# A change to a kernel

A Trainium2 kernel in Tile for eight cores. Each change is traced through the code before it is run; then its result is given, and at the end why.

## The inputs

From the reference program:

~~~python
kernel_name = 'mk_cond_seq_d2_seqx_r2_972a48'
~~~

The reference program's inputs, by name, type and shape, before any split over the cores:

~~~text
x: bfloat16 [8, 512, 512]
cond_256: bfloat16 [8, 128]
L0_cond_attn_gamma_w: bfloat16 [512, 128]
L0_cond_attn_beta_w: bfloat16 [512, 128]
L0_cond_W_q: bfloat16 [512, 512]
L0_cond_W_k: bfloat16 [512, 512]
L0_cond_W_v: bfloat16 [512, 512]
L0_cond_W_o: bfloat16 [512, 512]
L0_cond_attn_alpha_w: bfloat16 [512, 128]
L0_cond_ffn_gamma_w: bfloat16 [512, 128]
L0_cond_ffn_beta_w: bfloat16 [512, 128]
L0_cond_gate_w: bfloat16 [2048, 512]
L0_cond_hidden_w: bfloat16 [2048, 512]
L0_cond_out_w: bfloat16 [512, 2048]
L0_cond_out_b: bfloat16 [512]
L0_cond_ffn_alpha_w: bfloat16 [512, 128]
L1_cond_norm_w: bfloat16 [512, 128]
L1_cond_up_w: bfloat16 [4096, 512]
L1_cond_down_w: bfloat16 [512, 2048]
~~~

## The kernel

This version passes the check below.

~~~python
from concourse import mybir
import concourse.bass as bass
from concourse.masks import make_identity
AF = mybir.ActivationFunctionType
ALU = mybir.AluOpType
AX = mybir.AxisListType
ET = mybir.EngineType
BF = mybir.dt.bfloat16
F16 = mybir.dt.float16
F32 = mybir.dt.float32
def input_shard_spec():
    return {
        "x": (("core_a", "core_b", "hbm"), None, None),
        "cond_256": (("core_a", "core_b", "hbm"), None),
    }
def kernel(tc, ins, outs):
    nc = tc.nc
    P = 128
    SC = float((16 / 512) ** 0.5)
    x = ins["x"]
    cond = ins["cond_256"]
    out = outs[0]
    from contextlib import ExitStack
    with ExitStack() as es:
        wp = es.enter_context(tc.sbuf_pool(name="wp", bufs=1))
        sp = es.enter_context(tc.sbuf_pool(name="sp", bufs=1))
        rp = es.enter_context(tc.sbuf_pool(name="rp", bufs=2))
        pp = es.enter_context(tc.sbuf_pool(name="pp", bufs=3))
        ps_s = es.enter_context(tc.psum_pool(name="ps_s", bufs=3))
        ps_o = es.enter_context(tc.psum_pool(name="ps_o", bufs=1))
        ps_t = es.enter_context(tc.psum_pool(name="ps_t", bufs=1))
        ps_m = es.enter_context(tc.psum_pool(name="ps_m", bufs=3))
        es.enter_context(tc.manual_schedule(engines={ET.SP}))
        xs = sp.tile([P, 4, 512], BF, name="xs")
        tT = sp.tile([P, 1], BF, name="tT")
        nc.scalar.dma_start(out=xs[:], in_=x[0].rearrange("(t p) d -> p t d", p=P))
        nc.scalar.dma_start(out=tT[:], in_=cond.rearrange("b c -> c b"))
        outb = sp.tile([P, 512], BF, name="outb")
        modw = {}
        def load_mod(key):
            t = sp.tile([P, 512], BF, tag="modw", bufs=4, name="mw_" + key)
            nc.sync.dma_start_transpose(out=t[:].rearrange("p (a r) -> p a r", a=1), in_=ins[key][:, :])
            modw[key] = t
        load_mod("L0_cond_attn_gamma_w")
        load_mod("L0_cond_attn_beta_w")
        def wtile(key, rows):
            return wp.tile([P, 4, rows], BF, name="w_" + key)
        wA = wp.tile([P, 4, 4, 512], BF, tag="wA", name="wA")
        WqT, WkT, WvT, WoT = (wA[:, i] for i in range(4))
        gT = wtile("gate", 2048)
        hT_w = wtile("hid", 2048)
        upT = wtile("up", 4096)
        outT = wp.tile([P, 16, 512], BF, name="w_out")
        dnT = wp.tile([P, 16, 512], BF, name="w_dn")
        nc.sync.dma_start_transpose(out=WqT, in_=ins["L0_cond_W_q"][:, :])
        nc.sync.dma_start_transpose(out=WkT, in_=ins["L0_cond_W_k"][:, :])
        nc.sync.dma_start_transpose(out=WvT, in_=ins["L0_cond_W_v"][:, :])
        nc.sync.dma_start_transpose(out=WoT, in_=ins["L0_cond_W_o"][:, :])
        load_mod("L0_cond_attn_alpha_w")
        def thunk_rows(dst, key, r0, n):
            def f():
                nc.sync.dma_start_transpose(out=dst[:, :, r0:r0 + n], in_=ins[key][r0:r0 + n, :])
            return f
        def thunk_cols(dst, key, c0, n):
            def f():
                nc.sync.dma_start_transpose(out=dst[:, c0:c0 + n, :], in_=ins[key][:, c0 * 128:(c0 + n) * 128])
            return f
        queue = []
        queue.append(lambda: [load_mod(k) for k in ("L0_cond_ffn_gamma_w", "L0_cond_ffn_beta_w", "L0_cond_ffn_alpha_w", "L1_cond_norm_w")])
        for i in range(4):
            queue.append(thunk_rows(gT, "L0_cond_gate_w", i * 512, 512))
            queue.append(thunk_rows(hT_w, "L0_cond_hidden_w", i * 512, 512))
        for i in range(4):
            queue.append(thunk_cols(outT, "L0_cond_out_w", i * 4, 4))
        for i in range(8):
            queue.append(thunk_rows(upT, "L1_cond_up_w", (i // 2) * 512 + (i % 2) * 2048, 512))
        for i in range(4):
            queue.append(thunk_cols(dnT, "L1_cond_down_w", i * 4, 4))
        def pop(n):
            for _ in range(n):
                if queue:
                    queue.pop(0)()
        ident = sp.tile([P, P], F16, name="ident")
        make_identity(nc, ident[:])
        mhalf = sp.tile([P, 4], F32, name="mhalf")
        nc.gpsimd.memset(mhalf[:], -0.5)
        ones_f = sp.tile([P, P], F32, name="ones_f")
        nc.gpsimd.memset(ones_f[:], 1.0)
        m1536 = sp.tile([P, 1], F32, name="m1536")
        nc.gpsimd.memset(m1536[:], -1536.0)
        trep = sp.tile([P, P], BF, name="trep")
        nc.vector.tensor_scalar(out=trep[:], in0=ones_f[:], scalar1=tT[:, 0:1], scalar2=None, op0=ALU.mult)
        nc.gpsimd.dma_start(out=outb[:], in_=ins["L0_cond_out_b"].rearrange("(a d) -> a d", a=1).broadcast_to([P, 512]))
        cv = sp.tile([P, 20], F32, name="cv")
        def modvec(i, key):
            pc = ps_m.tile([P, 512], F32, tag="mm", name="pc")
            for c in range(4):
                nc.tensor.matmul(pc[:, c:c + 1], lhsT=modw[key][:, c * 128:(c + 1) * 128], rhs=tT[:, 0:1], start=True, stop=True)
            if i == 4:
                nc.vector.tensor_scalar(out=cv[:, 16:20], in0=pc[:, 0:4], scalar1=1.0, scalar2=None, op0=ALU.add)
            else:
                nc.vector.tensor_copy(cv[:, 4 * i:4 * i + 4], pc[:, 0:4])
        def alphavec(key, name):
            a = sp.tile([P, 512], F32, name=name)
            pc = ps_m.tile([P, 512], F32, tag="mm", name="pca")
            nc.tensor.matmul(pc[:], lhsT=trep[:], rhs=modw[key][:], start=True, stop=True)
            nc.scalar.copy(a[:], pc[:])
            return a
        def rstd_of(src, name):
            junk = rp.tile([P, 512], BF, tag="junk", name="junk")
            ss = rp.tile([P, 2], F32, tag="ss", bufs=4, name="ss")
            nc.scalar.activation(out=junk[:], in_=src, func=AF.Square, accum_out=ss[:, 0:1])
            nc.gpsimd.tensor_scalar(out=ss[:, 1:2], in0=ss[:, 0:1], scalar1=1.0 / 512, scalar2=1e-6, op0=ALU.mult, op1=ALU.add)
            rs = rp.tile([P, 1], F32, tag="rs", bufs=4, name="rs")
            nc.gpsimd.tensor_tensor(out=rs[:], in0=ss[:, 1:2], in1=mhalf[:, 0:1], op=ALU.pow)
            return rs
        def norm_T(src_of, tiles, dst, col0, gcol, bcol):
            n = len(tiles)
            for i, t in enumerate(tiles):
                rs = rstd_of(src_of(t), "n")
                xn = rp.tile([P, 512], F16, tag="xn", name="xn")
                nc.vector.tensor_scalar(out=xn[:], in0=src_of(t), scalar1=rs[:, 0:1], scalar2=None, op0=ALU.mult)
                pt = ps_t.tile([P, 4, 128], F16, tag="pt", name="pt")
                for c in range(4):
                    nc.tensor.transpose(out=pt[:, c, :], in_=xn[:, c * 128:(c + 1) * 128], identity=ident[:])
                for c in range(4):
                    o = dst[:, c, col0 + i * 128:col0 + (i + 1) * 128]
                    if bcol is None:
                        nc.scalar.activation(out=o, in_=pt[:, c, :], func=AF.Copy, scale=cv[:, gcol + c:gcol + c + 1])
                    else:
                        nc.scalar.activation(out=o, in_=pt[:, c, :], func=AF.Identity, scale=cv[:, gcol + c:gcol + c + 1], bias=cv[:, bcol + c:bcol + c + 1])
        modvec(0, "L0_cond_attn_gamma_w")
        modvec(1, "L0_cond_attn_beta_w")
        h1T = sp.tile([P, 4, 512], F16, tag="hT", name="h1T")
        norm_T(lambda t: xs[:, t, :], range(4), h1T, 0, 0, 4)
        QT = sp.tile([P, 4, 512], F16, name="QT")
        KT = sp.tile([P, 4, 512], F16, name="KT")
        V = sp.tile([P, 4, 512], F16, tag="V", name="V")
        def proj_q(g):
            p = ps_m.tile([P, 512], F32, tag="mm", name="pq")
            for c in range(4):
                nc.tensor.matmul(p[:], lhsT=WqT[:, c, g * 128:(g + 1) * 128], rhs=h1T[:, c, :], start=c == 0, stop=c == 3)
            nc.scalar.activation(out=QT[:, g, :], in_=p[:], func=AF.Copy, scale=SC)
        def proj_k(g):
            p = ps_m.tile([P, 512], F32, tag="mm", name="pk")
            for c in range(4):
                nc.tensor.matmul(p[:], lhsT=WkT[:, c, g * 128:(g + 1) * 128], rhs=h1T[:, c, :], start=c == 0, stop=c == 3)
            nc.scalar.copy(KT[:, g, :], p[:])
        def proj_v(t):
            p = ps_m.tile([P, 512], F32, tag="mm", name="pv")
            for c in range(4):
                nc.tensor.matmul(p[:], lhsT=h1T[:, c, t * 128:(t + 1) * 128], rhs=WvT[:, c, :], start=c == 0, stop=c == 3)
            nc.vector.tensor_copy(V[:, t, :], p[:])
        x1 = sp.tile([P, 4, 512], F32, name="x1")
        x2 = x1
        h2T = sp.tile([P, 4, 512], F16, name="h2T")
        woF = sp.tile([P, 4, 512], F16, name="woF")
        def attn_group(qt, g, rsum):
            nm = rp.tile([P, 4], F32, tag="nm", bufs=4, name="nm")
            pr = pp.tile([P, 4, 512], F16, tag="pr", name="pr")
            for j in range(4):
                s = ps_s.tile([P, 512], F32, tag="s", name="s")
                nc.tensor.matmul(s[:], lhsT=QT[32 * j:32 * j + 32, g, qt * 128:(qt + 1) * 128], rhs=KT[32 * j:32 * j + 32, g, :], start=True, stop=True)
                nc.vector.tensor_reduce(out=nm[:, j:j + 1], in_=s[:], axis=AX.X, op=ALU.max, negate=True)
                nc.scalar.activation(out=pr[:, j, :], in_=s[:], func=AF.Exp, bias=nm[:, j:j + 1], scale=1.0, accum_out=rsum[:, 4 * g + j:4 * g + j + 1])
            pT = pp.tile([P, 16, 128], F16, tag="pT", name="pT")
            nc.sync.dma_start_transpose(out=pT[:], in_=pr[:].rearrange("p a b -> p (a b)"))
            return pT
        def av_group(po, g, pT):
            for j in range(4):
                h = 4 * g + j
                for kt in range(4):
                    nc.tensor.matmul(po[:, h * 32:(h + 1) * 32], lhsT=pT[:, j * 4 + kt, :], rhs=V[:, kt, h * 32:(h + 1) * 32], start=kt == 0, stop=kt == 3)
        def attn_finish(qt, po, rsum):
            rec = rp.tile([P, 16], F32, tag="rec", name="rec")
            nc.vector.reciprocal(rec[:], rsum[:])
            o = rp.tile([P, 512], F16, tag="xn", name="osb")
            nc.vector.tensor_tensor(out=o[:].rearrange("p (h d) -> p h d", h=16), in0=po[:].rearrange("p (h d) -> p h d", h=16),
                                    in1=rec[:].rearrange("p (h a) -> p h a", a=1).broadcast_to([P, 16, 32]), op=ALU.mult)
            pt = ps_t.tile([P, 4, 128], F16, tag="pt", name="pto")
            for c in range(4):
                nc.tensor.transpose(out=pt[:, c, :], in_=o[:, c * 128:(c + 1) * 128], identity=ident[:])
            oT = rp.tile([P, 4, 128], F16, tag="oT", name="oT")
            nc.scalar.copy(oT[:], pt[:])
            py = ps_m.tile([P, 512], F32, tag="mm", name="py")
            for c in range(4):
                nc.tensor.matmul(py[:], lhsT=oT[:, c, :], rhs=woF[:, c, :], start=c == 0, stop=c == 3)
            nc.vector.tensor_tensor(out=x1[:, qt, :], in0=py[:], in1=xs[:, qt, :], op=ALU.add)
        for g in range(4):
            proj_q(g)
            proj_k(g)
        for t in range(4):
            proj_v(t)
        pop(1)
        for qt in range(4):
            rsum = rp.tile([P, 16], F32, tag="rsum", name="rsum")
            po = ps_o.tile([P, 512], F32, tag="po", name="po")
            for g in range(4):
                pT = attn_group(qt, g, rsum)
                av_group(po, g, pT)
                pop(1 if qt < 3 else 2)
            if qt == 0:
                a_bc = alphavec("L0_cond_attn_alpha_w", "a_bc")
                for c in range(4):
                    nc.gpsimd.tensor_tensor(out=woF[:, c, :], in0=WoT[:, c, :], in1=a_bc[:], op=ALU.mult)
                f_bc = alphavec("L0_cond_ffn_alpha_w", "f_bc")
                modvec(2, "L0_cond_ffn_gamma_w")
                modvec(3, "L0_cond_ffn_beta_w")
                modvec(4, "L1_cond_norm_w")
            attn_finish(qt, po, rsum)
            norm_T(lambda t: x1[:, t, :], [qt], h2T, qt * 128, 8, 12)
        pop(100)
        fb = sp.tile([P, 512], F32, name="fb")
        nc.gpsimd.tensor_tensor(out=fb[:], in0=outb[:], in1=f_bc[:], op=ALU.mult)
        for c in range(16):
            nc.gpsimd.tensor_tensor(out=outT[:, c, :].bitcast(F16), in0=outT[:, c, :], in1=f_bc[:], op=ALU.mult)
        gtall = wp.tile([P, 2, 16, 256], BF, tag="wA", name="gtall")
        def ffn(half):
            t0 = half * 256
            gt = gtall[:, half]
            for fc in range(8):
                pg = ps_m.tile([P, 2, 256], F32, tag="mm", name="pg")
                ph = ps_m.tile([P, 2, 256], F32, tag="mm", name="ph")
                for k in range(2):
                    f = (fc * 2 + k) * 128
                    for c in range(4):
                        nc.tensor.matmul(pg[:, k, :], lhsT=gT[:, c, f:f + 128], rhs=h2T[:, c, t0:t0 + 256], start=c == 0, stop=c == 3)
                sil = rp.tile([P, 2, 256], F32, tag="sil", name="sil")
                nc.scalar.activation(out=sil[:], in_=pg[:], func=AF.Silu)
                for k in range(2):
                    f = (fc * 2 + k) * 128
                    for c in range(4):
                        nc.tensor.matmul(ph[:, k, :], lhsT=hT_w[:, c, f:f + 128], rhs=h2T[:, c, t0:t0 + 256], start=c == 0, stop=c == 3)
                nc.vector.tensor_tensor(out=gt[:, fc * 2:fc * 2 + 2, :], in0=ph[:], in1=sil[:], op=ALU.mult)
            for i in range(2):
                t = half * 2 + i
                xb = rp.tile([P, 512], F32, tag="xb", name="xb")
                nc.gpsimd.tensor_tensor(out=xb[:], in0=x1[:, t, :], in1=fb[:], op=ALU.add)
                py = ps_m.tile([P, 512], F32, tag="mm", name="pf")
                for f in range(16):
                    nc.tensor.matmul(py[:], lhsT=gt[:, f, i * 128:(i + 1) * 128], rhs=outT[:, f, :].bitcast(F16), start=f == 0, stop=f == 15)
                nc.vector.tensor_tensor(out=x2[:, t, :], in0=py[:], in1=xb[:], op=ALU.add)
        ffn(0)
        ffn(1)
        ab = sp.tile([P, 8], F32, name="ab")
        for i in range(8):
            jb = rp.tile([P, 1024], BF, tag="jb", bufs=1, name="jb")
            nc.scalar.activation(out=jb[:], in_=dnT[:, 2 * i:2 * i + 2, :].rearrange("p a b -> p (a b)"), func=AF.Abs, accum_out=ab[:, i:i + 1])
        asum = sp.tile([P, 1], F32, name="asum")
        nc.vector.tensor_reduce(out=asum[:], in_=ab[:], axis=AX.X, op=ALU.add)
        pws = ps_m.tile([P, 512], F32, tag="mm", name="pws")
        nc.tensor.matmul(pws[:, 0:1], lhsT=ones_f[:], rhs=asum[:], start=True, stop=True)
        wm = sp.tile([P, 1], F32, name="wm")
        nc.vector.tensor_scalar(out=wm[:], in0=pws[:, 0:1], scalar1=1.0 / (512 * 2048), scalar2=1e-5, op0=ALU.mult, op1=ALU.max)
        ws = sp.tile([P, 1], F32, name="ws")
        nc.vector.reciprocal(ws[:], wm[:])
        for i in range(8):
            wa = rp.tile([P, 1024], F16, tag="wa", bufs=1, name="wa")
            src = dnT[:, 2 * i:2 * i + 2, :].rearrange("p a b -> p (a b)")
            dst = src
            nc.gpsimd.tensor_scalar(out=wa[:], in0=src, scalar1=ws[:, 0:1], scalar2=1536.0, op0=ALU.mult, op1=ALU.add)
            nc.gpsimd.tensor_scalar(out=wa[:], in0=wa[:], scalar1=1535.0, scalar2=1537.0, op0=ALU.max, op1=ALU.min)
            nc.gpsimd.tensor_scalar(out=dst, in0=wa[:], scalar1=-1536.0, scalar2=None, op0=ALU.add)
        h3T = sp.tile([P, 4, 512], F16, tag="hT", name="h3T")
        mine = sp.tile([P, 4, 512], BF, tag="V", name="mine")
        def l1(t):
            norm_T(lambda tt: x2[:, tt, :], [t], h3T, t * 128, 16, None)
            hb = pp.tile([P, 2048], BF, tag="pr", name="hb")
            am = rp.tile([P, 4], F32, tag="am", name="am")
            am4 = rp.tile([P, 4], F32, tag="am4", name="am4")
            for s in range(4):
                pg = ps_m.tile([P, 512], F32, tag="mm", name="pgl")
                for c in range(4):
                    nc.tensor.matmul(pg[:], lhsT=h3T[:, c, t * 128:(t + 1) * 128], rhs=upT[:, c, 2048 + s * 512:2048 + (s + 1) * 512], start=c == 0, stop=c == 3)
                ge = rp.tile([P, 512], F32, tag="sil", name="ge")
                nc.scalar.activation(out=ge[:], in_=pg[:], func=AF.Gelu)
                pv = ps_m.tile([P, 512], F32, tag="mm", name="pvl")
                for c in range(4):
                    nc.tensor.matmul(pv[:], lhsT=h3T[:, c, t * 128:(t + 1) * 128], rhs=upT[:, c, s * 512:(s + 1) * 512], start=c == 0, stop=c == 3)
                nc.vector.tensor_tensor(out=hb[:, s * 512:(s + 1) * 512], in0=pv[:], in1=ge[:], op=ALU.mult)
                nc.vector.tensor_reduce(out=am4[:, s:s + 1], in_=hb[:, s * 512:(s + 1) * 512], axis=AX.X, op=ALU.max, apply_absolute_value=True)
            nc.vector.tensor_reduce(out=am[:, 0:1], in_=am4[:], axis=AX.X, op=ALU.max)
            nc.vector.tensor_scalar(out=am[:, 1:2], in0=am[:, 0:1], scalar1=1e-5, scalar2=1.0 / 127, op0=ALU.max, op1=ALU.mult)
            nc.vector.reciprocal(am[:, 2:3], am[:, 1:2])
            nc.vector.tensor_tensor(out=am[:, 3:4], in0=am[:, 1:2], in1=wm[:], op=ALU.mult)
            hq = hb[:].bitcast(F16)
            nc.vector.tensor_scalar(out=hq, in0=hb[:], scalar1=am[:, 2:3], scalar2=1536.0, op0=ALU.mult, op1=ALU.add)
            hqT = pp.tile([P, 16, 128], BF, tag="pT", name="hqT")
            for q in range(4):
                pt = ps_t.tile([P, 4, 128], F16, tag="pt", name="ptq")
                for k in range(4):
                    nc.tensor.transpose(out=pt[:, k, :], in_=hq[:, (4 * q + k) * 128:(4 * q + k + 1) * 128], identity=ident[:])
                nc.scalar.activation(out=hqT[:, 4 * q:4 * q + 4, :], in_=pt[:], func=AF.Identity, bias=m1536[:, 0:1], scale=1.0)
            py = ps_m.tile([P, 512], F32, tag="mm", name="pd")
            for f in range(16):
                nc.tensor.matmul(py[:], lhsT=hqT[:, f, :], rhs=dnT[:, f, :], start=f == 0, stop=f == 15)
            nc.vector.scalar_tensor_tensor(out=mine[:, t, :], in0=py[:], scalar=am[:, 3:4], in1=x2[:, t, :], op0=ALU.mult, op1=ALU.add)
        for t in range(4):
            l1(t)
        every = [(gT if t < 2 else hT_w)[:, 2 * (t % 2):2 * (t % 2) + 2, :].rearrange("p a (b d) -> p (a b) d", d=512) for t in range(4)]
        with tc.collective(replica_groups=[list(range(8))], shared_outs=every, sems=4) as cc:
            sems = cc.sems
            for t in range(4):
                cc.remote_dma_broadcast_einops(every[t], mine[:, t, :], remote_sem=sems[t], repeat="R p f -> S p R f")
            for t in range(4):
                cc.wait_inc(sems[t], 16, acquire=[every[t]])
        for t in range(4):
            nc.sync.dma_start(out=out[:, t * 128:(t + 1) * 128, :].rearrange("r p d -> p r d"), in_=every[t])
~~~

## The check

Each version is built for the chip and then run in the instruction-level simulator with its race detector on. The run must end, and the outputs must be finite and agree with the reference within bounds. A version can fail by a data race, a semaphore race, a deadlock, NaN or inf, wrong values, a read of memory that it has not written, or a refusal by the build. The simulator fills memory that was never written with NaN and refuses most reads of bytes that still belong to an earlier tile. Tile gives a tile its slot at its first write; tiles of one tag take their slots in the order in which the code first writes them, while other ready work may be reordered; a deadlock over slots is found when the kernel is built.

## Change 1, to the kernel above

~~~diff
--- before.py
+++ after.py
@@ -33,12 +33,12 @@
         es.enter_context(tc.manual_schedule(engines={ET.SP}))
         xs = sp.tile([P, 4, 512], BF, name="xs")
         tT = sp.tile([P, 1], BF, name="tT")
-        nc.scalar.dma_start(out=xs[:], in_=x[0].rearrange("(t p) d -> p t d", p=P))
         nc.scalar.dma_start(out=tT[:], in_=cond.rearrange("b c -> c b"))
+        nc.sync.dma_start(out=xs[:], in_=x[0].rearrange("(t p) d -> p t d", p=P))
         outb = sp.tile([P, 512], BF, name="outb")
         modw = {}
         def load_mod(key):
-            t = sp.tile([P, 512], BF, tag="modw", bufs=4, name="mw_" + key)
+            t = sp.tile([P, 512], BF, name="mw_" + key)
             nc.sync.dma_start_transpose(out=t[:].rearrange("p (a r) -> p a r", a=1), in_=ins[key][:, :])
             modw[key] = t
         load_mod("L0_cond_attn_gamma_w")
@@ -55,8 +55,6 @@
         nc.sync.dma_start_transpose(out=WqT, in_=ins["L0_cond_W_q"][:, :])
         nc.sync.dma_start_transpose(out=WkT, in_=ins["L0_cond_W_k"][:, :])
         nc.sync.dma_start_transpose(out=WvT, in_=ins["L0_cond_W_v"][:, :])
-        nc.sync.dma_start_transpose(out=WoT, in_=ins["L0_cond_W_o"][:, :])
-        load_mod("L0_cond_attn_alpha_w")
         def thunk_rows(dst, key, r0, n):
             def f():
                 nc.sync.dma_start_transpose(out=dst[:, :, r0:r0 + n], in_=ins[key][r0:r0 + n, :])
@@ -66,16 +64,26 @@
                 nc.sync.dma_start_transpose(out=dst[:, c0:c0 + n, :], in_=ins[key][:, c0 * 128:(c0 + n) * 128])
             return f
         queue = []
-        queue.append(lambda: [load_mod(k) for k in ("L0_cond_ffn_gamma_w", "L0_cond_ffn_beta_w", "L0_cond_ffn_alpha_w", "L1_cond_norm_w")])
+        def thunk_mod(*keys):
+            return lambda: [load_mod(k) for k in keys]
+        queue.append(thunk_mod("L0_cond_attn_alpha_w"))
+        queue.append(lambda: nc.sync.dma_start_transpose(out=WoT, in_=ins["L0_cond_W_o"][:, :]))
+        queue.append(thunk_rows(gT, "L0_cond_gate_w", 0, 512))
+        queue.append(thunk_rows(hT_w, "L0_cond_hidden_w", 0, 512))
+        queue.append(thunk_mod("L0_cond_ffn_gamma_w", "L0_cond_ffn_beta_w"))
+        queue.append(thunk_rows(gT, "L0_cond_gate_w", 512, 512))
+        queue.append(thunk_rows(hT_w, "L0_cond_hidden_w", 512, 512))
+        for k in range(1, 2):
+            queue.append(thunk_rows(gT, "L0_cond_gate_w", k * 1024, 1024))
+            queue.append(thunk_rows(hT_w, "L0_cond_hidden_w", k * 1024, 1024))
+        queue.append(thunk_mod("L0_cond_ffn_alpha_w", "L1_cond_norm_w"))
+        queue.append(thunk_cols(outT, "L0_cond_out_w", 0, 8))
+        queue.append(thunk_cols(outT, "L0_cond_out_w", 8, 8))
+        for i in range(2):
+            queue.append(thunk_cols(dnT, "L1_cond_down_w", i * 8, 8))
         for i in range(4):
-            queue.append(thunk_rows(gT, "L0_cond_gate_w", i * 512, 512))
-            queue.append(thunk_rows(hT_w, "L0_cond_hidden_w", i * 512, 512))
-        for i in range(4):
-            queue.append(thunk_cols(outT, "L0_cond_out_w", i * 4, 4))
-        for i in range(8):
-            queue.append(thunk_rows(upT, "L1_cond_up_w", (i // 2) * 512 + (i % 2) * 2048, 512))
-        for i in range(4):
-            queue.append(thunk_cols(dnT, "L1_cond_down_w", i * 4, 4))
+            queue.append(thunk_rows(upT, "L1_cond_up_w", 2048 + i * 512, 512))
+            queue.append(thunk_rows(upT, "L1_cond_up_w", i * 512, 512))
         def pop(n):
             for _ in range(n):
                 if queue:
@@ -106,33 +114,48 @@
             nc.tensor.matmul(pc[:], lhsT=trep[:], rhs=modw[key][:], start=True, stop=True)
             nc.scalar.copy(a[:], pc[:])
             return a
-        def rstd_of(src, name):
+        def rstd_of(src, eng):
             junk = rp.tile([P, 512], BF, tag="junk", name="junk")
             ss = rp.tile([P, 2], F32, tag="ss", bufs=4, name="ss")
-            nc.scalar.activation(out=junk[:], in_=src, func=AF.Square, accum_out=ss[:, 0:1])
+            if eng == 0:
+                nc.scalar.activation(out=junk[:], in_=src, func=AF.Square, accum_out=ss[:, 0:1])
+            else:
+                nc.vector.tensor_tensor_reduce(out=junk[:], in0=src, in1=src, scale=1.0, scalar=0.0, op0=ALU.mult, op1=ALU.add, accum_out=ss[:, 0:1])
             nc.gpsimd.tensor_scalar(out=ss[:, 1:2], in0=ss[:, 0:1], scalar1=1.0 / 512, scalar2=1e-6, op0=ALU.mult, op1=ALU.add)
             rs = rp.tile([P, 1], F32, tag="rs", bufs=4, name="rs")
             nc.gpsimd.tensor_tensor(out=rs[:], in0=ss[:, 1:2], in1=mhalf[:, 0:1], op=ALU.pow)
             return rs
-        def norm_T(src_of, tiles, dst, col0, gcol, bcol):
-            n = len(tiles)
-            for i, t in enumerate(tiles):
-                rs = rstd_of(src_of(t), "n")
-                xn = rp.tile([P, 512], F16, tag="xn", name="xn")
-                nc.vector.tensor_scalar(out=xn[:], in0=src_of(t), scalar1=rs[:, 0:1], scalar2=None, op0=ALU.mult)
-                pt = ps_t.tile([P, 4, 128], F16, tag="pt", name="pt")
-                for c in range(4):
-                    nc.tensor.transpose(out=pt[:, c, :], in_=xn[:, c * 128:(c + 1) * 128], identity=ident[:])
-                for c in range(4):
-                    o = dst[:, c, col0 + i * 128:col0 + (i + 1) * 128]
-                    if bcol is None:
-                        nc.scalar.activation(out=o, in_=pt[:, c, :], func=AF.Copy, scale=cv[:, gcol + c:gcol + c + 1])
-                    else:
-                        nc.scalar.activation(out=o, in_=pt[:, c, :], func=AF.Identity, scale=cv[:, gcol + c:gcol + c + 1], bias=cv[:, bcol + c:bcol + c + 1])
+        def norm_T(src, t, dst, gcol, bcol, eng=0):
+            rs = rstd_of(src, eng)
+            xn = rp.tile([P, 512], F16, tag="xn", name="xn")
+            nc.vector.tensor_scalar(out=xn[:], in0=src, scalar1=rs[:, 0:1], scalar2=None, op0=ALU.mult)
+            pt = ps_t.tile([P, 4, 128], F16, tag="pt", name="pt")
+            for c in range(4):
+                nc.tensor.transpose(out=pt[:, c, :], in_=xn[:, c * 128:(c + 1) * 128], identity=ident[:])
+            raw = rp.tile([P, 4, 128], F16, tag="raw", name="raw")
+            nc.scalar.copy(raw[:], pt[:])
+            for c in range(4):
+                o = dst[:, c, t * 128:(t + 1) * 128]
+                if bcol is None:
+                    nc.gpsimd.tensor_scalar(out=o, in0=raw[:, c, :], scalar1=cv[:, gcol + c:gcol + c + 1], scalar2=None, op0=ALU.mult)
+                else:
+                    nc.gpsimd.tensor_scalar(out=o, in0=raw[:, c, :], scalar1=cv[:, gcol + c:gcol + c + 1], scalar2=cv[:, bcol + c:bcol + c + 1], op0=ALU.mult, op1=ALU.add)
         modvec(0, "L0_cond_attn_gamma_w")
         modvec(1, "L0_cond_attn_beta_w")
         h1T = sp.tile([P, 4, 512], F16, tag="hT", name="h1T")
-        norm_T(lambda t: xs[:, t, :], range(4), h1T, 0, 0, 4)
+        xn0 = sp.tile([P, 4, 512], F16, tag="V", name="xn0")
+        for t in range(4):
+            rs = rstd_of(xs[:, t, :], t % 2)
+            nc.vector.tensor_scalar(out=xn0[:, t, :], in0=xs[:, t, :], scalar1=rs[:, 0:1], scalar2=None, op0=ALU.mult)
+        for c in range(4):
+            pt = (ps_m if c < 3 else ps_t).tile([P, 4, 128], F16, tag="mm" if c < 3 else "pt", name="pt0")
+            for t in range(4):
+                nc.tensor.transpose(out=pt[:, t, :], in_=xn0[:, t, c * 128:(c + 1) * 128], identity=ident[:])
+            src = pt[:].rearrange("p a b -> p (a b)")
+            if c % 2 == 0:
+                nc.scalar.activation(out=h1T[:, c, :], in_=src, func=AF.Identity, scale=cv[:, c:c + 1], bias=cv[:, 4 + c:5 + c])
+            else:
+                nc.vector.tensor_scalar(out=h1T[:, c, :], in0=src, scalar1=cv[:, c:c + 1], scalar2=cv[:, 4 + c:5 + c], op0=ALU.mult, op1=ALU.add)
         QT = sp.tile([P, 4, 512], F16, name="QT")
         KT = sp.tile([P, 4, 512], F16, name="KT")
         V = sp.tile([P, 4, 512], F16, tag="V", name="V")
@@ -150,7 +173,7 @@
             p = ps_m.tile([P, 512], F32, tag="mm", name="pv")
             for c in range(4):
                 nc.tensor.matmul(p[:], lhsT=h1T[:, c, t * 128:(t + 1) * 128], rhs=WvT[:, c, :], start=c == 0, stop=c == 3)
-            nc.vector.tensor_copy(V[:, t, :], p[:])
+            nc.scalar.copy(V[:, t, :], p[:])
         x1 = sp.tile([P, 4, 512], F32, name="x1")
         x2 = x1
         h2T = sp.tile([P, 4, 512], F16, name="h2T")
@@ -186,62 +209,76 @@
             for c in range(4):
                 nc.tensor.matmul(py[:], lhsT=oT[:, c, :], rhs=woF[:, c, :], start=c == 0, stop=c == 3)
             nc.vector.tensor_tensor(out=x1[:, qt, :], in0=py[:], in1=xs[:, qt, :], op=ALU.add)
-        for g in range(4):
-            proj_q(g)
-            proj_k(g)
-        for t in range(4):
-            proj_v(t)
-        pop(1)
-        for qt in range(4):
+        a_bc = []
+        f_bc = []
+        fb = sp.tile([P, 512], F32, name="fb")
+        def attn_tile(qt, npop):
             rsum = rp.tile([P, 16], F32, tag="rsum", name="rsum")
             po = ps_o.tile([P, 512], F32, tag="po", name="po")
+            pTs = []
             for g in range(4):
-                pT = attn_group(qt, g, rsum)
-                av_group(po, g, pT)
-                pop(1 if qt < 3 else 2)
+                if qt == 0:
+                    proj_q(g)
+                    proj_k(g)
+                pTs.append(attn_group(qt, g, rsum))
+                pop(npop[g])
+                if qt == 0:
+                    proj_v(g)
+                if g == 1 and qt == 0:
+                    a_bc.append(alphavec("L0_cond_attn_alpha_w", "a_bc"))
+                    for c in range(4):
+                        nc.gpsimd.tensor_tensor(out=woF[:, c, :], in0=WoT[:, c, :], in1=a_bc[0][:], op=ALU.mult)
+                if qt > 0:
+                    av_group(po, g, pTs[g])
             if qt == 0:
-                a_bc = alphavec("L0_cond_attn_alpha_w", "a_bc")
-                for c in range(4):
-                    nc.gpsimd.tensor_tensor(out=woF[:, c, :], in0=WoT[:, c, :], in1=a_bc[:], op=ALU.mult)
-                f_bc = alphavec("L0_cond_ffn_alpha_w", "f_bc")
+                for g in range(4):
+                    av_group(po, g, pTs[g])
                 modvec(2, "L0_cond_ffn_gamma_w")
                 modvec(3, "L0_cond_ffn_beta_w")
+            if qt == 1:
+                f_bc.append(alphavec("L0_cond_ffn_alpha_w", "f_bc"))
                 modvec(4, "L1_cond_norm_w")
+                nc.gpsimd.tensor_tensor(out=fb[:], in0=outb[:], in1=f_bc[0][:], op=ALU.mult)
+                nc.gpsimd.tensor_scalar(out=f_bc[0][:], in0=f_bc[0][:], scalar1=0.5, scalar2=None, op0=ALU.mult)
+                for c in range(16):
+                    nc.gpsimd.tensor_tensor(out=outT[:, c, :].bitcast(F16), in0=outT[:, c, :], in1=f_bc[0][:], op=ALU.mult)
             attn_finish(qt, po, rsum)
-            norm_T(lambda t: x1[:, t, :], [qt], h2T, qt * 128, 8, 12)
+            norm_T(x1[:, qt, :], qt, h2T, 8, 12)
+        gtall = wp.tile([P, 4, 16, 128], BF, tag="wA", name="gtall")
+        def ffn(t):
+            t0 = t * 128
+            gt = gtall[:, t]
+            for fc in range(4):
+                pg = ps_m.tile([P, 4, 128], F32, tag="mm", name="pg")
+                ph = ps_m.tile([P, 4, 128], F32, tag="mm", name="ph")
+                for k in range(4):
+                    f = (fc * 4 + k) * 128
+                    for c in range(4):
+                        nc.tensor.matmul(pg[:, k, :], lhsT=gT[:, c, f:f + 128], rhs=h2T[:, c, t0:t0 + 128], start=c == 0, stop=c == 3)
+                th = rp.tile([P, 4, 128], F32, tag="sil", name="th")
+                nc.scalar.activation(out=th[:], in_=pg[:], func=AF.Tanh, scale=0.5)
+                nc.vector.scalar_tensor_tensor(out=th[:], in0=th[:], scalar=1.0, in1=pg[:], op0=ALU.add, op1=ALU.mult)
+                for k in range(4):
+                    f = (fc * 4 + k) * 128
+                    for c in range(4):
+                        nc.tensor.matmul(ph[:, k, :], lhsT=hT_w[:, c, f:f + 128], rhs=h2T[:, c, t0:t0 + 128], start=c == 0, stop=c == 3)
+                nc.vector.tensor_tensor(out=gt[:, fc * 4:fc * 4 + 4, :], in0=ph[:], in1=th[:], op=ALU.mult)
+            xb = rp.tile([P, 512], F32, tag="xb", bufs=1, name="xb")
+            nc.gpsimd.tensor_tensor(out=xb[:], in0=x1[:, t, :], in1=fb[:], op=ALU.add)
+            py = ps_m.tile([P, 512], F32, tag="mm", name="pf")
+            for f in range(16):
+                nc.tensor.matmul(py[:], lhsT=gt[:, f, :], rhs=outT[:, f, :].bitcast(F16), start=f == 0, stop=f == 15)
+            nc.vector.tensor_tensor(out=x2[:, t, :], in0=py[:], in1=xb[:], op=ALU.add)
+        pop(3)
+        attn_tile(0, (1, 1, 1, 1))
+        attn_tile(1, (1, 1, 1, 2))
+        ffn(0)
+        attn_tile(2, (1, 1, 1, 1))
+        ffn(1)
+        attn_tile(3, (1, 2, 2, 2))
         pop(100)
-        fb = sp.tile([P, 512], F32, name="fb")
-        nc.gpsimd.tensor_tensor(out=fb[:], in0=outb[:], in1=f_bc[:], op=ALU.mult)
-        for c in range(16):
-            nc.gpsimd.tensor_tensor(out=outT[:, c, :].bitcast(F16), in0=outT[:, c, :], in1=f_bc[:], op=ALU.mult)
-        gtall = wp.tile([P, 2, 16, 256], BF, tag="wA", name="gtall")
-        def ffn(half):
-            t0 = half * 256
-            gt = gtall[:, half]
-            for fc in range(8):
-                pg = ps_m.tile([P, 2, 256], F32, tag="mm", name="pg")
-                ph = ps_m.tile([P, 2, 256], F32, tag="mm", name="ph")
-                for k in range(2):
-                    f = (fc * 2 + k) * 128
-                    for c in range(4):
-                        nc.tensor.matmul(pg[:, k, :], lhsT=gT[:, c, f:f + 128], rhs=h2T[:, c, t0:t0 + 256], start=c == 0, stop=c == 3)
-                sil = rp.tile([P, 2, 256], F32, tag="sil", name="sil")
-                nc.scalar.activation(out=sil[:], in_=pg[:], func=AF.Silu)
-                for k in range(2):
-                    f = (fc * 2 + k) * 128
-                    for c in range(4):
-                        nc.tensor.matmul(ph[:, k, :], lhsT=hT_w[:, c, f:f + 128], rhs=h2T[:, c, t0:t0 + 256], start=c == 0, stop=c == 3)
-                nc.vector.tensor_tensor(out=gt[:, fc * 2:fc * 2 + 2, :], in0=ph[:], in1=sil[:], op=ALU.mult)
-            for i in range(2):
-                t = half * 2 + i
-                xb = rp.tile([P, 512], F32, tag="xb", name="xb")
-                nc.gpsimd.tensor_tensor(out=xb[:], in0=x1[:, t, :], in1=fb[:], op=ALU.add)
-                py = ps_m.tile([P, 512], F32, tag="mm", name="pf")
-                for f in range(16):
-                    nc.tensor.matmul(py[:], lhsT=gt[:, f, i * 128:(i + 1) * 128], rhs=outT[:, f, :].bitcast(F16), start=f == 0, stop=f == 15)
-                nc.vector.tensor_tensor(out=x2[:, t, :], in0=py[:], in1=xb[:], op=ALU.add)
-        ffn(0)
-        ffn(1)
+        ffn(2)
+        ffn(3)
         ab = sp.tile([P, 8], F32, name="ab")
         for i in range(8):
             jb = rp.tile([P, 1024], BF, tag="jb", bufs=1, name="jb")
@@ -257,14 +294,13 @@
         for i in range(8):
             wa = rp.tile([P, 1024], F16, tag="wa", bufs=1, name="wa")
             src = dnT[:, 2 * i:2 * i + 2, :].rearrange("p a b -> p (a b)")
-            dst = src
-            nc.gpsimd.tensor_scalar(out=wa[:], in0=src, scalar1=ws[:, 0:1], scalar2=1536.0, op0=ALU.mult, op1=ALU.add)
-            nc.gpsimd.tensor_scalar(out=wa[:], in0=wa[:], scalar1=1535.0, scalar2=1537.0, op0=ALU.max, op1=ALU.min)
-            nc.gpsimd.tensor_scalar(out=dst, in0=wa[:], scalar1=-1536.0, scalar2=None, op0=ALU.add)
+            nc.vector.tensor_scalar(out=wa[:], in0=src, scalar1=ws[:, 0:1], scalar2=1536.0, op0=ALU.mult, op1=ALU.add)
+            nc.vector.tensor_scalar(out=wa[:], in0=wa[:], scalar1=1535.0, scalar2=1537.0, op0=ALU.max, op1=ALU.min)
+            nc.vector.tensor_scalar(out=src, in0=wa[:], scalar1=-1536.0, scalar2=None, op0=ALU.add)
         h3T = sp.tile([P, 4, 512], F16, tag="hT", name="h3T")
         mine = sp.tile([P, 4, 512], BF, tag="V", name="mine")
         def l1(t):
-            norm_T(lambda tt: x2[:, tt, :], [t], h3T, t * 128, 16, None)
+            norm_T(x2[:, t, :], t, h3T, 16, None)
             hb = pp.tile([P, 2048], BF, tag="pr", name="hb")
             am = rp.tile([P, 4], F32, tag="am", name="am")
             am4 = rp.tile([P, 4], F32, tag="am4", name="am4")
~~~

### Trace

1. The hunks in order.
- Loads: `xs` moves from the scalar queue to `nc.sync.dma_start`. The tag `modw` with 4 slots becomes one tile per key.
- Queue: `WoT` and the attention alpha become thunks. Gate and hidden get one 1024-row piece each, out and down get 8-column pieces, and down comes before up.
- `rstd_of` gains a VectorE branch. `norm_T` copies PSUM to a new tag `raw`, and GpSimd applies gamma and beta.
- The first norm uses `xn0` in tag `V`, with four `pt0` tiles in tags `mm` and `pt`.
- `proj_v` evacuates on ScalarE.
- `attn_tile` replaces the loop. On tile 0 all `av_group` calls follow the four groups. `fb` and the `outT` scaling move into tile 1.
- `ffn` runs per 128 tokens, with Tanh in place of Silu. `gtall` becomes [P,4,16,128] and `xb` drops to one buffer.
- The weight rounding moves to VectorE, and `l1` calls the new `norm_T`.

2. Space, in bytes per partition, small tiles padded to 32.
- wp: wA 16384 + gate 16384 + hid 16384 + up 32768 + out 16384 + dn 16384 = 114688.
- sp: xs 4096, outb 1024, seven mw 7168, ident 256, ones_f 512, trep 256, cv 96, a_bc and f_bc 4096, hT/V/QT/KT 16384, x1 8192, h2T and woF 8192, fb 2048, and seven small tiles 224, giving 52544.
- rp: junk, xn, raw and oT 2048 each, xb, jb and wa 2048 each, sil 4096, ss/rs/nm/rec/rsum 640, am and am4 128, giving 19200.
- pp: 3 × 4096 × 2 = 24576.
- The sum is 211008. The Trainium skill's SBUF page leaves about 208 KiB, so about 1,800 bytes remain and it fits, narrowly. PSUM stays at 3+1+1+3 = 8 banks; a `pt0` of 1024 bytes fits an `mm` bank.

3. Is every weight popped before its reader is traced? Numbering the queue: 0 attn alpha, 1 Wo, 2 gate 0, 3 hid 0, 4 ffn gamma/beta, 5 gate 512, 6 hid 512, 7 gate 1024, 8 hid 1024, 9 ffn alpha and L1 norm, 10–11 out, 12–13 down, 14–21 up.
- `pop(3)` takes 0–2. Tile 0 with (1,1,1,1) takes 3–6, tile 1 with (1,1,1,2) takes 7–11, tile 2 takes 12–15, and tile 3 with (1,2,2,2) takes 16–21.
- `woF` at g = 1 of tile 0 needs 0 and 1: popped. `modvec(2)` and `modvec(3)` need 4: popped at g = 1.
- `alphavec("L0_cond_ffn_alpha_w", "f_bc")` and `modvec(4)` need 9: popped at g = 2 of tile 1. The `outT` scaling needs 10 and 11: popped at g = 3.
- `ffn(0)` reads all gate and hidden rows, covering 0–512, 512–1024 and 1024–2048. Up rows cover 2048–4095 and 0–2047. No read precedes its writer.

4. Tile 0 holds four `pT` tiles while `pp` has `bufs=3`. Does the fourth deadlock?
- SP is in code order through `manual_schedule(engines={ET.SP})`. Its sequence is pT0, item 3, pT1, item 4, pT2, item 5, pT3, item 6.
- pT3 is first written by its transpose and needs the slot of pT0, which frees after `av_group(po, 0, pTs[0])`. That call is traced later.
- Those matmuls need pT0, `po` and all of `V`. `V[:, 3, :]` comes from `proj_v(3)`, traced after pT3's transpose.
- `proj_v(3)` needs `h1T`, `WvT` (loaded early on SP) and an `mm` slot. The `mm` tiles ahead of it are `proj_q`, `proj_k`, earlier `proj_v` and `pca`, whose data are items already ahead of pT3 on SP. None reads pT3 or item 6.
- Only SP is pinned. PE and ACT work that is ready can be scheduled while SP is blocked, so `proj_v(3)` and group 0 proceed, the slot frees, and pT3 follows. There is no cycle.
- Tile 1's first `pT` needs pT1's slot, freed by group 1 of tile 0. `pr` slot 0 is freed by the pT0 transpose, which precedes.

5. The other shared tags.
- `V`: `xn0` is read only by the `pt0` transposes, then `V` follows, then `mine` after the last `av_group`.
- `wA`: `gtall` is first written in `ffn(0)`; Wq, Wk, Wv and the Wo reads for `woF` are all in tile 0, and the Wo load is in `pop(3)`.
- `hT`: `h1T` is last read by `proj_v(3)`, before `h3T`.
- `pt0` for c = 0,1,2 takes `mm` and for c = 3 takes `pt`; each is released by its own evacuation. One-buffer `xb` is read at the end of each `ffn`. No circular wait appears.

6. Engine legality.
- In the new `norm_T`, does GpSimd touch PSUM? `nc.scalar.copy(raw[:], pt[:])` moves it first; GpSimd reads `raw` and `cv`, both SBUF.
- `scalar_tensor_tensor(out=th, in0=th, scalar=1.0, in1=pg)` has one PSUM tensor, within the PSUM page's limit of one for VectorE.
- `tensor_tensor_reduce` takes `xs` twice, from one quadrant, with an F32 `accum_out`; only discarded `junk` is BF. The builder's definition of this call is not printed, and the verdict cannot rest on it.
- `pt0` transposes F16 to F16 in 128-element unit-step runs, which the PSUM page's paired-slot rule keeps at their own addresses.

7. Do four accumulation groups in one bank, `pg[:, k, :]`, destroy one another? The PSUM page states that a first matmul clears bits over the bank, not data. Group k finishes its four matmuls before k+1 starts in the code, so no partial sum is open when bits clear. The bank is read only afterwards: ACT Tanh, then VectorE, which needs `th`, so these two reads are ordered. In `po` the 16 heads likewise run in sequence.

8. Values.
- silu(g) = 0.5·g·(1 + tanh(g/2)). `th` holds (tanh + 1)·g, twice silu. The factor 0.5 enters through `f_bc[0]`, halved in place before `outT` is scaled.
- Is `fb` also halved? `fb` is computed from `f_bc` before the halving, so the bias keeps the full alpha. Correct.
- `h1T` by column block c uses `cv[:, c]` and `cv[:, 4 + c]`; gamma sits in 0–3 and beta in 4–7. `src` flattens (token tile, 128) to 512 tokens. `h2T` uses 8 and 12, `h3T` uses 16.
- `x2 = x1`: `ffn(t)` writes row block t after `xb` and after `norm_T` of that block; tile t+1 touches another block.
- The rounding through F16 at 1536 on VectorE keeps fp32 arithmetic and an F16 write, with the same operators.

9. DMA streams. All transposes remain on SP, so the DMA page's hazard of two transposing streams does not arise. `xs` as a plain copy on SP is read only through Tile's tracked dependency. The remote broadcast into `gT` and `hT_w` lies after `ffn(3)` and `l1` in the code; its block is untouched.

10. Weighing. No certain fault was found. The riskiest new access is the fourth `pT` write in tile 0 into a three-slot tag. It closes because `av_group(po, 0, pTs[0])` and `proj_v(3)` depend on nothing behind that transpose on SP. What remains is the margin of about 1,800 bytes and the unprinted rules of `tensor_tensor_reduce`. The forecast is a pass.

Verdict before the run: it passes the check (chance of passing: 75 in 100).

### Result

The version passed the check.

## Why change 1 passed

A near version read memory that it had not written, or went out of bounds:

~~~text
concourse.bass_interp.WorkerFailure: Worker process crashed during simulation: 1 (exit code 1), 2 (exit code 1), 3 (exit code 1), 4 (exit code 1), 5 (exit code 1), 6 (exit code 1), 7 (exit code 1), 8 (exit code 1)
Worker 1 raised RuntimeError: Attempt to read data for sbuf tensor w_out_133 (id: 15) accessed memory that's uninitialized
(The other workers' errors are in this exception's `raised`, and on stderr.)
~~~

From that version to this one:

~~~diff
--- before.py
+++ after.py
@@ -272,5 +272,5 @@
         pop(3)
         attn_tile(0, (1, 1, 1, 1))
-        attn_tile(1, (1, 1, 1, 1))
+        attn_tile(1, (1, 1, 1, 2))
         ffn(0)
         attn_tile(2, (1, 1, 1, 1))
~~~

The tightest place is the count of pops before `outT` is rescaled in tile 1. The out weights are queue items 10 and 11, `thunk_cols(outT, "L0_cond_out_w", 0, 8)` and `thunk_cols(outT, "L0_cond_out_w", 8, 8)`. `pop(3)` takes items 0–2, and `attn_tile(0, (1, 1, 1, 1))` takes 3–6. `attn_tile(1, (1, 1, 1, 2))` takes 7, 8, 9, then 10 and 11 together at g = 3, before `for c in range(16)` reads every `outT[:, c, :]`.

The near version has `(1, 1, 1, 1)`, which stops at item 10. Columns 8–15 of `outT` then have no writer traced before GpSimd reads them; item 11 would be popped only in tile 2. The message says uninitialized memory was read in `w_out_133`, and `outT` is the tile created as `name="w_out"`. It does not name the instruction; likely it is the scaling at c = 8, since `ffn(0)` reads the same columns later.

The deciding rule, as the code and the message suggest: in straight code, Tile of itself orders a read only behind a write already traced. In the kernel before the change, the four out pieces were already popped in tile 2, and `pop(100)` then emptied the queue ahead of this scaling. Here only the last 2 of tile 1 brings item 11 ahead of it.

On a chip. No chip run of this version is shown, and a pass in the simulator leaves that open.

The trace in hindsight. The forecast was right. Step 3 decided it: it numbers the queue and finds that 10 and 11 are "popped at g = 3", which is g = 3 of tile 1, exactly the count the near version lacks. Recounted, step 2's 211008 bytes and about 1,800 spare agree. Step 4 is false where "the `mm` tiles ahead of it are `proj_q`, `proj_k`, earlier `proj_v` and `pca`": two `pc` and three `pt0` tiles also precede; none reads `pT`, so its conclusion stands. Step 6's "only discarded `junk` is BF" holds for the outputs alone, since the input `xs` is BF too. Step 10 ranked the four `pT` tiles riskiest, though the proven edge was the pop count. The pass settles the space margin, the slot cycle and, for the builder, `tensor_tensor_reduce`. Step 9 leaves the peers' sends into `gT` and `hT_w` closed only by this core's code order.

To carry over. When weight loads are drained from a queue by per-stage pop counts and their consumer moves to an earlier stage, number the queue and sum the pops up to that consumer, checking that the last piece of the weight is included.
